# A change to a kernel

A Trainium2 kernel in raw Bass. Each change is traced through the code before it is run; then its result is given, and at the end why.

## The inputs

From the reference program:

~~~python
kernel_name = 'mk_xattn_ffn_d2_seqx_r8_6004d9'
~~~

The reference program's inputs, by name, type and shape:

~~~text
x: float32 [8, 256, 128]
ctx_1024: float32 [8, 256, 128]
mask_BxSxS2_ik1: int32 [8, 256, 256]
mask_BxS2_bf1: bool [8, 256]
L0_xattn_w_q: float32 [128, 128]
L0_xattn_w_k: float32 [128, 128]
L0_xattn_w_v: float32 [128, 128]
L0_xattn_w_o: float32 [128, 128]
L0_ffn_gate_weight: float32 [32, 128]
L0_ffn_e_score_correction_bias: float32 [32]
L0_ffn_experts_gate_up: float32 [32, 128, 128]
L0_ffn_experts_down: float32 [32, 128, 64]
L0_ffn_shared_gate_w: float32 [128, 128]
L0_ffn_shared_up_w: float32 [128, 128]
L0_ffn_shared_down_w: float32 [128, 128]
L1_xattn_ln_x_g: float32 [128]
L1_xattn_ln_x_b: float32 [128]
L1_xattn_ln_l_g: float32 [128]
L1_xattn_ln_l_b: float32 [128]
L1_xattn_qn_g: float32 [64]
L1_xattn_kn_g: float32 [64]
L1_xattn_Wq: float32 [128, 1024]
L1_xattn_Wkv: float32 [128, 2048]
L1_xattn_Wout: float32 [1024, 128]
L1_xattn_bout: float32 [128]
L1_ffn_router_w: float32 [8, 128]
L1_ffn_W1: float32 [8, 128, 512]
L1_ffn_b1: float32 [8, 512]
L1_ffn_W2: float32 [8, 512, 128]
L1_ffn_b2: float32 [8, 128]
~~~

## The kernel

This version passes the check below. Parts that the changes do not touch are left out, as marked.

~~~python
from contextlib import ExitStack
import numpy as np
import concourse.bass as bass
from concourse import mybir
F32 = mybir.dt.float32
F16 = mybir.dt.float16
BF16 = mybir.dt.bfloat16
I32 = mybir.dt.int32
U32 = mybir.dt.uint32
U8 = mybir.dt.uint8
ALU = mybir.AluOpType
ACT = mybir.ActivationFunctionType
AX = mybir.AxisListType
ds = bass.ds
P = 128
D = 128
B = 8
S = 256
T = B * S
NT = T // P
QT = S // P
# ... lines 22 to 28 left out
AHEAD = [(0,), (1, 2), (3,), (4, 5), (6, 7), (), (), ()]
# ... lines 30 to 36 left out
        self.engine, self.sem, self.base, self.steps = engine, sem, 0, 0
    def start(self, base):
        self.base, self.steps = base, 0
    def then(self, instruction):
        instruction.then_inc(self.sem, 1)
        self.steps += 1
        self.engine.wait_ge(self.sem, self.base + self.steps)
def bc(ap, shape, axis):
    return ap.unsqueeze(axis).to_broadcast(shape)
def layer_norm_all(dve, chain, sem_centred, sem_squared, sem_var, sem_root, src, out, squares, small, count, meanwhile=None):
    total, shift, var, inv = (small[:, i * NT:(i + 1) * NT] for i in range(4))
# ... lines 48 to 66 left out
        ins = dve.bn_stats(stats[:, t, :], src[:, t, :])
    chain.then(ins)
    for t in tiles:
        ins = dve.bn_aggr(moments[:, t, :], stats[:, t, :])
# ... lines 71 to 73 left out
        ins = dve.tensor_scalar(out[:, t, :], src[:, t, :], moments[:, t, 0:1], inv[:, t:t + 1], ALU.subtract, ALU.mult)
# ... lines 75 to 83 left out
def project_layer0(nc, io, keep):
    with ExitStack() as ctx:
        def sb(name, shape, dt):
            return ctx.enter_context(nc.sbuf_tensor(name, shape, dt))
        def sem(name):
            return ctx.enter_context(nc.semaphore(name))
# ... lines 90 to 105 left out
        x_in, ctx_in, w_in, mask_in, mask_k_in = (sem(f"a_{n}") for n in ("x_in", "ctx_in", "w_in", "mask_in", "mask_k_in"))
# ... lines 107 to 111 left out
        bank_ready, hi_done, lo_done, stored = (sem(f"a_{n}") for n in ("bank_ready", "hi_done", "lo_done", "stored"))
# ... lines 113 to 188 left out
        def _(dve):
# ... lines 190 to 200 left out
            inv = layer_norm_all(dve, chain, centred, squared, var_done, root_done, xr, nrm, squares, small, 1, split)
# ... lines 202 to 207 left out
            for n, (kind, g) in enumerate(jobs):
# ... lines 209 to 211 left out
                hi, lo = (x_hi, x_lo) if kind == "t" else (parts[:, i + (0 if kind == "q" else 2), :] for i in range(2))
# ... lines 213 to 217 left out
def load_stack(sp, io, stack, name, b, loaded):
    hi, lo = (io["parts"][i + (2 if name == "k" else 0)].rearrange("(h j) t -> j h t", j=K0)[:, :, b * S:b * S + S]
# ... lines 220 to 223 left out
def attend_layer0(nc, io, keep):
    with ExitStack() as ctx:
# ... lines 226 to 229 left out
        def sem(name):
            return ctx.enter_context(nc.semaphore("b_" + name))
# ... lines 232 to 252 left out
        scored, exp_done, hi_done, lo_done, weighed, mix_taken = (sem(n) for n in (
# ... lines 254 to 272 left out
        def _(pool):
            for buf in range(RING):
                nc.gpsimd.memset(v_cols[buf][:, :, :, K0:K0 + 1], 1.0).then_inc(ones_done, 1)
            for b in range(B):
# ... lines 277 to 279 left out
                values = v_all[:, QT * b:QT * b + QT, :].rearrange("p t (h j) -> p (t h) j", j=K0)
# ... lines 281 to 284 left out
        def _(pe):
            def row_scores_of(b, par, p):
                for qt in range(QT):
                    first = isinstance(b, int) and b == 0 and p == 0
# ... lines 289 to 335 left out
            def step(b, buf, turn=0, ahead=True, behind=True):
# ... lines 337 to 343 left out
                for p in range(NP0):
                    rows = AHEAD[p] if ahead else ()
# ... lines 346 to 419 left out
        def _(dve):
# ... lines 421 to 427 left out
            def low(b, p):
                dve.wait_ge(exp_done, b * NP0 + p + 1)
                dve.wait_ge(hi_done, b * NP0 + p + 1)
                if not (isinstance(b, int) and b == 0 and p < PBUF):
                    dve.wait_ge(weighed, b * NP0 + p - PBUF + 1)
                dve.tensor_tensor(p_lo[p % PBUF][:], probs[p % 2][:], p_hi[p % PBUF][:], ALU.subtract).then_inc(lo_done, 1)
# ... lines 434 to 443 left out
            def add(b):
                dve.wait_ge(out_ready, b + 1)
                rows = xr[:, ds(QT * b, QT), :]
                dve.tensor_tensor(rows, misc[:, S:2 * S].rearrange("p (t d) -> p t d", t=QT), rows,
                                  ALU.add).then_inc(added, 1)
            def step(b, ahead=True, behind=True):
                for p in range(NP0):
                    rows = AHEAD[p] if ahead else ()
# ... lines 452 to 479 left out
PAIRS = E0 // 2
CH = 512
NCH = T // CH
HIDDEN_SCALE = 16.0
H1 = 16
D1 = 64
HU = H1 // 2
PU = HU // 2
NK1 = 2 * S
KT = NK1 // P
# ... lines 490 to 492 left out
def experts_layer0(nc, io, keep):
    with ExitStack() as ctx:
# ... lines 495 to 498 left out
        def sem(name):
            return ctx.enter_context(nc.semaphore("c_" + name))
# ... lines 501 to 503 left out
        var, inv = sb("var", [P, NT], F32), sb("inv", [P, NT], F32)
# ... lines 505 to 507 left out
        bias = sb("bias", [P, E0], F32)
# ... lines 509 to 519 left out
        rest = sb("rest", [P, NT, E0], F32)
        total, scale = sb("total", [P, NT], F32), sb("scale", [P, NT], F32)
# ... lines 522 to 527 left out
        gated = [sb(f"gated{i}", [P, CH], F32) for i in range(2)]
        upped = [sb(f"upped{i}", [P, CH], F32) for i in range(2)]
        hidden = [sb(f"hidden{i}", [P, CH], F32) for i in range(2)]
# ... lines 531 to 533 left out
        ctx_rows, ctx_nrm = sb("ctx_rows", [P, NT, D], F32), sb("ctx_nrm", [P, NT, D], F32)
        ctx_sum, ctx_shift, ctx_var, ctx_inv = (sb(n, [P, NT], F32) for n in ("ctx_sum", "ctx_shift", "ctx_var", "ctx_inv"))
        ctx_turned, lat_turned = sb("ctx_turned", [P, T], F32), sb("lat_turned", [P, T], F32)
        wq, wkv = sb("wq", [P, H1 * D1], F32), sb("wkv", [P, 2 * H1 * D1], F32)
        wq_hi, wq_lo, wkv_hi, wkv_lo = (keep[n] for n in ("wq_hi", "wq_lo", "wkv_hi", "wkv_lo"))
        norm_w, eps = sb("norm_w", [P, 4], F32), sb("eps", [P, 1], F32)
        q_gain, k_gain = sb("q_gain", [P, D1], F32), sb("k_gain", [P, D1], F32)
        mask8, mask_bias = sb("mask8", [B, S], U8), sb("mask_bias", [B, S], F16)
        acc = psum("acc", [P, T])
        gate_ps, up_ps, weight_ps, misc = (psum(n, [P, CH]) for n in ("gate_ps", "up_ps", "weight_ps", "misc"))
        ring = [gate_ps, up_ps, weight_ps, misc]
# ... lines 545 to 552 stand in the diff
        w_split, w_lo_done = sem("w_split"), sem("w_lo_done")
        h_hi_done, h_lo_done = sem("h_hi_done"), sem("h_lo_done")
        weight_banks = [weight_ps, misc]
        gate_ready, up_ready, weight_ready, gate_taken, up_taken, hidden_done, down_done = (sem(n) for n in (
            "gate_ready", "up_ready", "weight_ready", "gate_taken", "up_taken", "hidden_done", "down_done"))
# ... lines 558 to 560 left out
        def _(sp):
            sp.dma_start(gate[:], io["gate0"]).then_inc(gate_in, 16)
            sp.dma_start(bias[:], io["bias0"].partition_broadcast(P)).then_inc(bias_in, 16)
            sp.dma_start(counting[:], io["counting"].partition_broadcast(P)).then_inc(bias_in, 16)
            sp.dma_start(spread[:], io["spread0"]).then_inc(spread_in, 16)
            def load(k, par):
                sp.dma_start(w[par][:], io["w0"].rearrange("k p a d -> k p (a d)")[ds(k, 1)].rearrange("k p c -> p (k c)")
# ... lines 568 to 574 stand in the diff
            sp.dma_start(norm_w[:], io["norm_w"]).then_inc(layer1_in, 16)
            sp.dma_start(q_gain[:], io["q_gain"].partition_broadcast(P)).then_inc(layer1_in, 16)
            sp.dma_start(k_gain[:], io["k_gain"].partition_broadcast(P)).then_inc(layer1_in, 16)
            sp.dma_start(keep["bout"][:], io["bout"].partition_broadcast(P)).then_inc(keep["bout_in"], 16)
            sp.dma_start(keep["wout"][:], io["wout"]).then_inc(keep["wout_in"], 16)
            with sp.Fori(0, PAIRS // 2 - 1) as j:
# ... lines 581 to 584 left out
            sp.wait_ge(w_lo_done, 2 * (PAIRS - 1))
            load(PAIRS, 0)
            sp.wait_ge(eps_mask, 2)
            sp.dma_start(io["mask_bias"], mask_bias[:]).then_inc(mask_out, 16)
            sp.wait_ge(mask_out, 16)
        @block.gpsimd
        def _(pool):
            def split(j, k, par, first, end):
                if first == 0:
                    pool.wait_ge(w_in[par], 16 * (j + 1))
                if not (isinstance(k, int) and k < 2):
                    if first == 0:
                        pool.wait_ge(up_ready, NCH * (k - 1))
                    else:
                        pool.wait_ge(down_done, NCH * (k - 1))
                n = end - first
                at = 2 * k + (first > 0)
                hi, lo, whole = (x[par][:, first:end, :] for x in (w_hi, w_lo, w))
                nc.gpsimd.tensor_tensor(hi, whole, bc(nothing[:, first:end], (P, n, P), 2), ALU.add).then_inc(w_split, 1)
                pool.wait_ge(w_split, at + 1)
                nc.gpsimd.tensor_tensor(lo, whole, hi, ALU.subtract).then_inc(w_lo_done, 1)
            def low(k, c):
                n = NCH * k + c
                pool.wait_ge(h_hi_done, n + 1)
                nc.gpsimd.tensor_tensor(h_lo[c][:], hidden[c % 2][:], h_hi[c][:], ALU.subtract).then_inc(h_lo_done, 1)
# ... lines 610 to 616 stand in the diff
                pool.wait_ge(ctx_taken, 2 * g + 2)
                nc.gpsimd.tensor_tensor(keep["ctx_lo"][:, cols], ctx_turned[:, cols], keep["ctx_hi"][:, cols], ALU.subtract)
            def pair(j, k, par, also=()):
                ahead = not (isinstance(k, int) and (k == 0 or k == PAIRS))
                if ahead:
                    split(j, k + 1, 1 - par, 0, 2)
                for c in range(NCH):
                    low(k, c)
                    if c < len(also):
                        work, n = also[c]
                        work(n)
                    if ahead and c == LAG0 - 1:
                        split(j, k + 1, 1 - par, 2, 3)
            nc.gpsimd.memset(eps[:], EPS).then_inc(eps_mask, 1)
# ... lines 631 to 645 stand in the diff
            def three(out, a_hi, a_lo, b_hi, b_lo):
                pe.matmul(out, a_hi, b_hi, start=True, stop=False)
                pe.matmul(out, a_lo, b_hi, start=False, stop=False)
                return pe.matmul(out, a_hi, b_lo, start=False, stop=True)
            for g in range(4):
# ... lines 651 to 660 left out
            def down(k, par, c):
# ... lines 662 to 664 left out
                pe.wait_ge(h_lo_done, n + 1)
                first = isinstance(k, int) and k == 0
                last = isinstance(k, int) and k == PAIRS
                out = acc[:, CH * c:CH * c + CH]
                pe.matmul(out, w_hi[par][:, 2, :], h_hi[c][:], start=first, stop=False)
                pe.matmul(out, w_lo[par][:, 2, :], h_hi[c][:], start=False, stop=False)
                pe.matmul(out, w_hi[par][:, 2, :], h_lo[c][:], start=False, stop=last).then_inc(down_done, 1)
            def chunk(k, par, c, routed=True):
                n = NCH * k + c
                cols = slice(CH * c, CH * c + CH)
                first = isinstance(k, int) and k == 0 and c == 0
                if not first:
                    pe.wait_ge(gate_taken, n)
                three(gate_ps[:], w_hi[par][:, 0, :], w_lo[par][:, 0, :], x_hi[:, cols], x_lo[:, cols]).then_inc(gate_ready, 1)
# ... lines 679 to 686 stand in the diff
                for c in range(NCH):
                    chunk(k, par, c, routed)
                    if c >= LAG0:
                        down(k, par, c - LAG0)
                    elif not (isinstance(k, int) and k == 0):
# ... lines 692 to 698 stand in the diff
                    pe.wait_ge(ctx_taken, 2)
                for i in range(4):
                    mm = pe.transpose(ring[g % 3][:, P * i:P * i + P], ctx_nrm[:, 4 * g + i, :], ident32[:])
                mm.then_inc(ctx_ready, 1)
# ... lines 703 to 710 left out
            pe.wait_ge(ctx_taken, 8)
            pair(0, 1, 1)
            with pe.Fori(1, PAIRS // 2) as j:
                pair(j, 2 * j, 0)
                pair(j, 2 * j + 1, 1)
            pair(PAIRS // 2, PAIRS, 0)
            def turn_back(g):
                pe.wait_ge(y_taken, g + 1)
                for i in range(4):
# ... lines 720 to 728 stand in the diff
            turn_back(3)
            for g in range(4):
                pe.wait_ge(norm_done, 4 + g + 1)
                for i in range(4):
# ... lines 733 to 735 left out
        def _(act):
            def root(n):
                tiles = slice(4 * (n % 4), 4 * (n % 4) + 4)
                act.wait_ge(var_done, n + 1)
                act.activation(var[:, tiles], var[:, tiles], ACT.Sqrt).then_inc(root_done, 1)
# ... lines 741 to 754 stand in the diff
                n = NCH * k + c
                act.wait_ge(hidden_done, n + 1)
                if not (isinstance(k, int) and k == 0):
                    act.wait_ge(down_done, n - NCH + 1)
                act.copy(h_hi[c][:], hidden[c % 2][:]).then_inc(h_hi_done, 1)
            def silus(k):
                for c in range(NCH):
# ... lines 762 to 788 stand in the diff
                if t % 4 == 3:
                    ins.then_inc(ctx_done, 1)
            for g in range(4):
                cols = slice(CH * g, CH * g + CH)
# ... lines 793 to 810 stand in the diff
                act.mul(y_t[:, CH * g:CH * g + CH], acc[:, CH * g:CH * g + CH], 1.0 / HIDDEN_SCALE).then_inc(y_taken, 1)
            def take_latents(g):
                cols = slice(CH * g, CH * g + CH)
                act.wait_ge(turned, 4 + g + 1)
                for out in (keep["lat_hi"], lat_turned):
                    act.activation(out[:, cols], ring[g][:], ACT.Identity, bias=norm_w[:, 3:4], scale=norm_w[:, 2:3]).then_inc(hi_done, 1)
            outcome(0)
            outcome(1)
            high(PAIRS, NCH - 1)
# ... lines 820 to 830 left out
        def _(dve):
# ... lines 832 to 834 left out
            def centre(g):
                tiles = slice(4 * g, 4 * g + 4)
                statistics(dve, chain, xr, stats, moments, tiles_of(g))
                dve.tensor_scalar(var[:, tiles], moments[:, tiles, 1], EPS, None, ALU.add).then_inc(var_done, 1)
            def norm(g):
                tiles = slice(4 * g, 4 * g + 4)
                dve.wait_ge(root_done, g + 1)
                chain.then(dve.reciprocal(inv[:, tiles], var[:, tiles]))
                normed(dve, nrm, xr, moments, inv, tiles_of(g)).then_inc(norm_done, 1)
            def low(g):
                cols = slice(CH * g, CH * g + CH)
                dve.wait_ge(hi_done, g + 1)
                dve.tensor_tensor(x_lo[:, cols], ring[g][:], x_hi[:, cols], ALU.subtract).then_inc(lo_done, 1)
            centre(0)
            centre(1)
# ... lines 850 to 862 stand in the diff
            low(3)
            def hiddens(k, routed=True):
                for c in range(NCH):
# ... lines 866 to 880 stand in the diff
            hiddens(0, routed=False)
            chain.then(dve.tensor_reduce(group[:].rearrange("p t g -> p (t g)"),
                                         choice[:].rearrange("p t (g e) -> p (t g) e", g=G0), AX.X, ALU.max))
            def pick(values, n, count, out):
                for t in range(NT):
                    ins = dve.max(top[:, t, :], values[:, t, :])
                chain.then(ins)
                for t in range(NT):
                    ins = dve.max_index(top_at[:, t, :], top[:, t, :], values[:, t, :])
                chain.then(ins)
# ... lines 891 to 903 left out
            dve.wait_ge(ctx_steps, 4)
            dve.reciprocal(ctx_inv[:], ctx_var[:]).then_inc(ctx_inverse, 1)
            dve.wait_ge(ctx_inverse, 1)
            dve.tensor_tensor(ctx_shift[:], ctx_shift[:], ctx_inv[:], ALU.mult).then_inc(ctx_inverse, 1)
            chain.then(dve.tensor_tensor(combine[:], score[:], picked[:], ALU.mult))
            chain.then(dve.tensor_reduce(total[:], combine[:], AX.X, ALU.add))
            chain.then(dve.tensor_scalar(total[:], total[:], 1e-20, None, ALU.add))
            chain.then(dve.reciprocal(scale[:], total[:]))
            chain.then(dve.tensor_scalar(scale[:], scale[:], SCALE0, None, ALU.mult))
            chain.then(dve.tensor_tensor(combine[:], combine[:], bc(scale[:], (P, NT, E0), 2), ALU.mult))
            chain.then(dve.tensor_copy(parts[:, :, 0:E0], combine[:]))
# ... lines 915 to 928 stand in the diff
                dve.tensor_tensor(rows, ring[g][:].rearrange("p (t d) -> p t d", t=4), rows, ALU.add).then_inc(y_added, 1)
            def centre_latents(g):
                tiles = slice(4 * g, 4 * g + 4)
                dve.wait_ge(y_added, g + 1)
                statistics(dve, chain, xr, stats, moments, tiles_of(g))
                dve.tensor_scalar(var[:, tiles], moments[:, tiles, 1], 1.0 + EPS, EPS * EPS, ALU.mult, ALU.add).then_inc(var_done, 1)
            def norm_latents(g):
                tiles = slice(4 * g, 4 * g + 4)
                dve.wait_ge(root_done, 4 + g + 1)
                chain.then(dve.reciprocal(inv[:, tiles], var[:, tiles]))
                normed(dve, nrm, xr, moments, inv, tiles_of(g)).then_inc(norm_done, 1)
            def low_latents(g):
                cols = slice(CH * g, CH * g + CH)
                dve.wait_ge(hi_done, 4 + 2 * g + 2)
# ... lines 943 to 959 left out
KQ = [("k", t) for t in range(KT)] + [("q", t) for t in range(QT)]
# ... lines 961 to 966 left out
PLACES = KT // WIDE
# ... lines 968 to 979 left out
def plan_step(s, first, last):
# ... lines 981 to 984 left out
    for word in ORDER[p].split():
        name, at = word.rstrip("0123456789"), tuple(int(c) for c in word if c.isdigit())
# ... lines 987 to 990 left out
        elif name in ("w", "n") or word in ("L10", "L11", "P1"):
# ... lines 992 to 994 left out
        elif name in ("o", "do"):
            keep = s == 2 and not first
        else:
# ... lines 998 to 1000 left out
            elif name in ("tk", "tq", "v", "dv", "norm", "hi", "low"):
# ... lines 1002 to 1004 left out
                at += (of,)
        if keep:
            out.append(("d", (name[1:],) + at) if name in ("dk", "dq", "dv", "do") else (name,) + at)
    return out
# ... lines 1009 to 1028 stand in the diff
START = unit_start()
END = [("L", 1, x) for x in range(PLACES)] * (LOWS[1] == "V") + [("P", 1)] * (LOWS[1] == "P")
END += [("w", 0), ("w", 1), ("n",), ("a", 0), ("a", 1), ("o",), ("d", ("o",))]
def number(events, bank, counts):
    counts, out, uses = list(counts), [], {}
    for event in events:
        use = uses[event[1]] if event[0] == "d" else (bank, counts[bank])
        out.append((event, use))
        if event[0] in MISC:
# ... lines 1038 to 1046 left out
class Batch:
    def __init__(self, b, first=False, last=False):
        self.b, self.first, self.last = b, first, last
# ... lines 1050 to 1052 left out
        else:
            one, whole = totals(sum(steps_of(True, False), [])), totals(sum(steps_of(False, False), []))
# ... lines 1055 to 1061 left out
        self.end = counts
# ... lines 1063 to 1066 left out
def attend_layer1(nc, io, keep):
    with ExitStack() as ctx:
# ... lines 1069 to 1072 left out
        def sem(name):
            return ctx.enter_context(nc.semaphore("e_" + name))
# ... lines 1075 to 1080 left out
        raw = [sb(f"raw{i}", [P, 6, HU, D1], F32) for i in range(2)]
        squares = [sb(f"squares{i}", [P, HU, D1], F32) for i in range(2)]
        sum_sq = sb("sum_sq", [P, 6 * HU], F32)
        inv, newton = sb("inv", [P, 6 * HU], F32), sb("newton", [P, 6 * HU], F32)
        halved = sb("halved", [P, 6 * HU], I32)
        natural = sb("natural", [P, 6, HU, P], F16)
        probs = [sb(f"probs{i}", [P, KT, S], F32) if LOWS[i] == "P" else None for i in range(2)]
# ... lines 1088 to 1099 left out
        cleared, fixed, biased = sem("cleared"), sem("fixed"), sem("biased")
        misc_ready, misc_taken = [sem(f"misc_ready{i}") for i in range(MBANKS)], [sem(f"misc_taken{i}") for i in range(MBANKS)]
        summed_sq, inv_steps, inv_done, normed, hi_done, low_done, v_high = (sem(n) for n in (
# ... lines 1103 to 1114 left out
        def normed_at(u, j):
            return (6 + QT) * u + j + 1 + max(0, j + 1 - KT)
# ... lines 1117 to 1165 left out
        def _(pool):
            for par in range(2):
                nc.gpsimd.memset(q_high[par][:].bitcast(F32), 0.0).then_inc(cleared, 1)
                nc.gpsimd.memset(k_high[par][:].bitcast(F32), 0.0).then_inc(cleared, 1)
            pool.wait_ge(keep["bout_in"], 16)
            for g in range(4):
                rows = xr[:, 4 * g:4 * g + 4, :]
                nc.gpsimd.tensor_tensor(rows, rows, bc(keep["bout"][:], (P, 4, D), 1), ALU.add).then_inc(biased, 1)
            def norm(u, par, j):
                pool.wait_ge(inv_done, u + 1)
                nc.gpsimd.tensor_tensor(raw[par][:, j], raw[par][:, j], bc(inv[:, HU * j:HU * j + HU], (P, HU, D1), 2),
                                        ALU.mult).then_inc(normed, 1)
                if j >= KT:
                    pool.wait_ge(normed, normed_at(u, j) - 1)
                    nc.gpsimd.tensor_tensor(raw[par][:, j], raw[par][:, j], bc(keep["qk_gain"][:], (P, HU, D1), 1),
                                            ALU.mult).then_inc(normed, 1)
            def low(u, par, j):
                at = slice(D1, P) if j < KT else slice(0, D1)
                hi = slice(0, D1) if j < KT else slice(D1, P)
                pool.wait_ge(hi_done, 6 * u + j + 1)
                nc.gpsimd.tensor_tensor(natural[:, j, :, at], raw[par][:, j], natural[:, j, :, hi],
                                        ALU.subtract).then_inc(low_done, 1)
            def low_probs(q, buf, i):
# ... lines 1189 to 1198 stand in the diff
                    hf = s // PU
                    for event, use in events:
                        if event[0] == "norm":
                            norm(UB * b + hf + event[2], (hf + event[2]) % UB, event[1])
                        elif event[0] == "low":
                            low(UB * b + hf + event[2], (hf + event[2]) % UB, event[1])
# ... lines 1205 to 1211 left out
        def _(pe):
# ... lines 1213 to 1221 left out
            def shared(event, use, b, hf):
# ... lines 1223 to 1225 left out
                hi, lo = (keep["ctx_hi"], keep["ctx_lo"]) if of_ctx else (keep["lat_hi"], keep["lat_lo"])
# ... lines 1227 to 1243 left out
            def rows(q, par, p, i, qt):
# ... lines 1245 to 1250 left out
            def weigh(q, u, i, par, p):
# ... lines 1252 to 1256 left out
                for qt in range(QT):
                    at = slice(P * qt, P * qt + P)
                    out = mix[:, i, (D1 + 1) * qt:(D1 + 1) * (qt + 1)]
                    for kt in range(KT):
                        values = v_cols[par][:, kt, h, :]
                        first, last = qt == 0 and kt == 0, kt == KT - 1
# ... lines 1263 to 1281 left out
            for event, use in START_EVENTS:
# ... lines 1283 to 1287 left out
                elif name == "r":
                    i, qt, pair = event[1:]
# ... lines 1290 to 1296 left out
            def batch(bt):
                b = bt.b
                turned = None
                for s, events, _ in bt.steps():
                    hf, p = s // PU, s % PU
                    q = 2 * PU * b + s
                    for event, use in events:
# ... lines 1304 to 1322 left out
                        elif name == "s":
# ... lines 1324 to 1329 left out
                            if not (bt.first and at < SBANKS):
                                before = at - SBANKS if at >= SBANKS else (HALVES - 1 - bank) // SBANKS * SBANKS + bank - HALVES
                                pair, place = before // (2 * PLACES), before % (2 * PLACES)
# ... lines 1333 to 1356 left out
        def _(act):
# ... lines 1358 to 1441 left out
            pair = 2 * PU - 2
            for event, use in end_events():
                if event[0] == "a" and ATTENDED_BY == "A":
                    take_attended(use, pair)
                    pair += 1
        @block.vector
# ... lines 1448 to 1454 stand in the diff
                j = t + (KT if name == "q" else 0)
                dve.wait_ge(misc_taken[use[0]], use[1] + 1)
                if j == 0 and not (isinstance(u, int) and u == 0):
                    dve.wait_ge(inv_done, u)
                dve.tensor_reduce(sum_sq[:, HU * j:HU * j + HU], squares[j % 2][:], AX.X, ALU.add).then_inc(summed_sq, 1)
            def invert(u):
                dve.wait_ge(summed_sq, 6 * (u + 1))
                if not (isinstance(u, int) and u == 0):
                    dve.wait_ge(normed, (6 + QT) * u)
# ... lines 1464 to 1466 left out
                chain.then(dve.tensor_scalar(inv[:].bitcast(I32), halved[:], -1.0, RSQRT_BITS, ALU.mult, ALU.add))
                for i in range(NEWTON):
                    chain.then(dve.tensor_tensor(newton[:], inv[:], inv[:], ALU.mult))
                    chain.then(dve.scalar_tensor_tensor(out=newton[:], in0=newton[:], scalar=-0.5, in1=sum_sq[:], op0=ALU.mult, op1=ALU.mult))
                    step = dve.scalar_tensor_tensor(out=inv[:], in0=newton[:], scalar=1.5, in1=inv[:], op0=ALU.add, op1=ALU.mult)
# ... lines 1472 to 1477 stand in the diff
                cols = v_cols[par][:, event[1], :, :]
                dve.tensor_tensor(cols[:, :, D1 + 1:2 * D1 + 1], misc[bank][:].rearrange("p (h d) -> p h d", h=HU), cols[:, :, 0:D1],
                                  ALU.subtract).then_inc(misc_taken[bank], 1)
            def maximum(q, buf, i, qt):
                n = 4 * q + 2 * i + qt
                dve.wait_ge(rows_ready, n + 1)
                dve.tensor_reduce(neg_max[buf][:, 2 * i + qt:2 * i + qt + 1], row_scores[qt % RBANKS][:], AX.X, ALU.max, negate=True).then_inc(max_done, 1)
            def low_probs(q, buf, i, half, n):
                dve.wait_ge(exp_done, 2 * (PLACES * (2 * q + i) + half + 1))
                at = slice(WIDE * half, WIDE * half + WIDE)
                dve.tensor_tensor(p_lo[buf][i][:, at, :], scores[n % SBANKS][:], p_hi[buf][i][:, at, :], ALU.subtract).then_inc(lo_done[i], 1)
# ... lines 1489 to 1492 left out
            def take_turned(event, use, par):
# ... lines 1494 to 1496 left out
                dve.tensor_copy(stack[:, :, P * t:P * t + P].bitcast(F32), bank[:].rearrange("p (h t) -> p h t", h=HU)).then_inc(taken, 1)
            def take_attended(use, pair):
                bank, taken = filled(use)
                dve.tensor_copy(attended_t[:, pair, :], bank[:, 0:S]).then_inc(taken, 1)
            def scale(q, buf):
                dve.wait_ge(weighed, 2 * (q + 1))
                dve.reciprocal(inverse[:], mixed[:, :, :, D1]).then_inc(inverted, 1)
                dve.wait_ge(inverted, q + 1)
                out = attended[buf][:].rearrange("p t (i d) -> p i t d", i=2)
                dve.tensor_tensor(out, mixed[:, :, :, 0:D1], bc(inverse[:], (P, 2, QT, D1), 3), ALU.mult).then_inc(att_done, 1)
            def add(b, use):
                bank, n = use
                dve.wait_ge(misc_ready[bank], n + 1)
                rows = xr[:, ds(QT * (b - 1), QT), :]
                if b == 1:
                    dve.wait_ge(biased, 4)
                dve.tensor_tensor(rows, misc[bank][:, 0:S].rearrange("p (t d) -> p t d", t=QT), rows, ALU.add).then_inc(misc_taken[bank], 1)
            for event, use in START_EVENTS:
                name, *rest = event
                if name == "d" and rest[0][0] in ("k", "q"):
# ... lines 1517 to 1525 stand in the diff
            def batch(bt):
                b = bt.b
                for s, events, start in bt.steps():
                    hf, p = s // PU, s % PU
                    q = 2 * PU * b + s
                    u = UB * b + hf
                    for event, use in events:
                        name, *rest = event
# ... lines 1534 to 1556 left out
            pair = 2 * PU - 2
# ... lines 1558 to 1569 left out
FB = F1 // P
# ... lines 1571 to 1577 left out
def experts_layer1(nc, io, keep, out):
    with ExitStack() as ctx:
# ... lines 1580 to 1583 left out
        def sem(name):
            return ctx.enter_context(nc.semaphore("f_" + name))
# ... lines 1586 to 1612 left out
        hidden = [sb(f"hidden{i}", [P, FB, 512], F32) for i in range(2)]
# ... lines 1614 to 1623 left out
        steps, norm_done, turned, hi_done, lo_done, w_hi_done, w_lo_done = (sem(n) for n in (
            "steps", "norm_done", "turned", "hi_done", "lo_done", "w_hi_done", "w_lo_done"))
        router_split, logits_ready, shifted, powers = (sem(n) for n in ("router_split", "logits_ready", "shifted", "powers"))
        parts_done, parts_turned, parts_taken, cleared = (sem(n) for n in ("parts_done", "parts_turned", "parts_taken", "cleared"))
# ... lines 1628 to 1633 left out
        pieces = []
# ... lines 1635 to 1683 left out
        def _(pe):
# ... lines 1685 to 1762 left out
            def answers(e, buf):
                pe.wait_ge(hid_taken, FB * (NCHUNK + e))
# ... lines 1765 to 1779 left out
        def _(act):
            act.wait_ge(keep["w1_in"], 16)
            act.copy(w1_hi[:, 0], w1[:, 0]).then_inc(w_hi_done, 1)
            layer_norm_all_act(act, centred, squared, var_done, root_done, nrm, squares, small, 2)
            act.wait_ge(small_in, 64)
            act.copy(carried[:, :, D:2 * D], xr[:]).then_inc(carried_done, 1)
            act.copy(carried[:, :, 2 * D], ids[:]).then_inc(carried_done, 1)
            act.copy(w1_hi[:, 1:E1], w1[:, 1:E1]).then_inc(w_hi_done, 1)
            for g in range(4):
                act.wait_ge(turned, g + 1)
                act.copy(x_hi[:, 512 * g:512 * g + 512], hid[g][:]).then_inc(hi_done, 1)
            def relu(e, n, fb, buf, width):
                act.wait_ge(hid_ready, n + 1)
                act.activation(hidden[buf][:, fb, 0:width], hid[fb][:, 0:width], ACT.Relu,
                               bias=b1[:, ds(e * FB + fb, 1)]).then_inc(hid_taken, 1)
# ... lines 1795 to 1801 stand in the diff
                    act.wait_ge(y_ready, c - 1)
                relu(0, n, fb, c % 2, 512)
            for g in range(-(-ST // 4)):
                n = min(4, ST - 4 * g) * P
                act.wait_ge(turned, 5 + g)
                if g == 0:
                    act.wait_ge(hid_ready, FB * NCHUNK)
                act.copy(x_hi[:, 512 * g:512 * g + n], hid[g % 4][:, 0:n]).then_inc(hi_done, 1)
# ... lines 1810 to 1818 left out
        def _(dve):
            chain = Chain(dve, steps)
            inv = layer_norm_all(dve, chain, centred, squared, var_done, root_done, xr, nrm, squares, small, 2)
            dve.tensor_tensor(nrm[:], nrm[:], bc(inv, (P, NT, D), 2), ALU.mult).then_inc(norm_done, 1)
# ... lines 1823 to 1825 left out
            dve.tensor_tensor(router_lo[:], router[:], router_hi[:], ALU.subtract).then_inc(router_split, 1)
# ... lines 1827 to 1829 left out
            dve.memset(parts[:], 0.0).then_inc(cleared, 1)
# ... lines 1831 to 1842 left out
            for t in range(NT):
                ins = dve.max(top[:, t, :], logits[:, t, :])
            chain.then(ins)
            for t in range(NT):
                ins = dve.max_index(top_at[:, t, :], top[:, t, :], logits[:, t, :])
# ... lines 1848 to 1884 left out
            for n, (t, c) in enumerate(compares):
# ... lines 1886 to 1897 left out
                for cells, op, at in ops:
                    ins = dve.tensor_scalar(compared[:, n % 2, cells], bank[:, cells], mine, None, op, ALU.add, accum_out=counts[:, t, at:at + 1])
                if 0 <= own < RC:
                    ins = dve.scalar_tensor_tensor(out=tied[:], in0=bank[:, own:own + P], scalar=mine, in1=below[:],
# ... lines 1902 to 1937 left out
def build(nc, io, out):
    with ExitStack() as ctx:
        def sb(name, shape, dt):
            return ctx.enter_context(nc.sbuf_tensor(name, shape, dt))
        keep = {
            "xr": sb("xr", [P, NT, D], F32),
            "nrm": sb("nrm", [P, NT, D], F32),
            "ident32": sb("ident32", [P, P], F32),
            "ident16": sb("ident16", [P, P], F16),
            "ident_b": sb("ident_b", [P, P], BF16),
# ... lines 1948 to 1952 left out
        io["parts"] = nc.dram_tensor("parts_scratch", (4, P, T), F16, kind="Internal").ap()
        with ExitStack() as layer0:
# ... lines 1955 to 1959 left out
            keep["v_all"] = layer0.enter_context(nc.sbuf_tensor("v_all", [P, NT, D], F32))
            project_layer0(nc, io, keep)
            attend_layer0(nc, io, keep)
        io["mask_bias"] = nc.dram_tensor("mask_scratch", (B, S), F16, kind="Internal").ap()
# ... lines 1964 to 1979 left out
        io["placed"] = nc.dram_tensor("placed_scratch", (ST * P, CARRY), F32, kind="Internal").ap()
# ... lines 1981 to 1994 left out
def layout(inputs):
    a = {k: np.asarray(v) for k, v in inputs.items()}
    mask = a["mask_BxSxS2_ik1"]
    def rows(x):
# ... lines 1999 to 2033 left out
def kernel(**inputs):
# ... lines 2035 to 2038 left out
    io = {k[3:]: nc.dram_tensor(k, v.shape, mybir.dt.from_np(v.dtype), kind="ExternalInput").ap() for k, v in arrays.items()}
# ... lines 2040 to 2043 left out
~~~

## The check

Each version is built for the chip and then run in the instruction-level simulator with its race detector on. The run must end, and the outputs must be finite and agree with the reference within bounds. A version can fail by a data race, a semaphore race, a deadlock, NaN or inf, wrong values, a read of memory that it has not written, or a refusal by the build. The simulator fills memory that was never written with NaN and refuses most reads of bytes that still belong to an earlier tile. The race detector takes semaphore waits and drains, with what follows from them, as order. Queue order serves between TensorE's matmuls and transposes, except in the row-tile case below; on another engine it does not order a compute instruction's write after an earlier compute instruction's read, whatever the distance. It also counts as data races, when nothing orders them, two engines on one PSUM bank and 32-partition quadrant, reads included; two matmuls from different row tiles of one tiling mode into one bank and quadrant; and two Pool instructions in which different Q7 cores both read or both write the same 16 partitions, the cores being counted from each operand's start partition. A wait on an engine's compute instruction covers its earlier compute instructions. Most reads of SBUF or PSUM bytes last written under another tensor's name are refused, padding included.

## Change 1, to the kernel above

~~~diff
--- before.py
+++ after.py
@@ -545,8 +545,8 @@
         w_in = [sem(f"w_in{i}") for i in range(2)]
         gate_in, bias_in, spread_in = sem("gate_in"), sem("bias_in"), sem("spread_in")
         var_done, root_done = sem("var_done"), sem("root_done")
-        layer1_in, mask_out, ctx_steps, ctx_inverse, ctx_done, ctx_ready, ctx_taken, eps_mask = (sem(n) for n in (
-            "layer1_in", "mask_out", "ctx_steps", "ctx_inverse", "ctx_done", "ctx_ready", "ctx_taken", "eps_mask"))
+        ctx_in, layer1_in, mask_out, ctx_steps, ctx_inverse, ctx_done, ctx_ready, ctx_taken, eps_mask = (sem(n) for n in (
+            "ctx_in", "layer1_in", "mask_out", "ctx_steps", "ctx_inverse", "ctx_done", "ctx_ready", "ctx_taken", "eps_mask"))
         steps, norm_done, turned, hi_done, lo_done = (sem(n) for n in ("steps", "norm_done", "turned", "hi_done", "lo_done"))
         gate_split, logits_done, scored, parts_done, parts_turned, parts_taken = (sem(n) for n in (
             "gate_split", "logits_done", "scored", "parts_done", "parts_turned", "parts_taken"))
@@ -568,7 +568,7 @@
                              ).then_inc(w_in[par], 16)
             load(0, 0)
             load(1, 1)
-            sp.dma_start(ctx_rows[:], io["ctx_rows"]).then_inc(layer1_in, 16)
+            sp.dma_start(ctx_rows[:], io["ctx_rows"]).then_inc(ctx_in, 16)
             sp.dma_start(wq[:], io["wq1"]).then_inc(layer1_in, 16)
             sp.dma_start(wkv[:], io["wkv1"]).then_inc(layer1_in, 16)
             sp.dma_start(mask8[:], io["mask8"]).then_inc(layer1_in, 16)
@@ -610,7 +610,7 @@
             pieces = [(wq_lo, wq, wq_hi, 512 * n) for n in range(2)] + [(wkv_lo, wkv, wkv_hi, 512 * n) for n in range(4)]
             def weight_low(n):
                 lo, whole, hi, at = pieces[n]
-                pool.wait_ge(ctx_steps, 6)
+                pool.wait_ge(ctx_steps, 4 + n + 1)
                 nc.gpsimd.tensor_tensor(lo[:, at:at + 512], whole[:, at:at + 512], hi[:, at:at + 512], ALU.subtract)
             def context_low(g):
                 cols = slice(CH * g, CH * g + CH)
@@ -631,15 +631,15 @@
             for k in range(2):
                 split(0, k, k, 0, 2)
                 split(0, k, k, 2, 3)
-            pool.wait_ge(layer1_in, 112)
+            pool.wait_ge(layer1_in, 96)
             nc.gpsimd.tensor_scalar(mask_bias[:], mask8[:], 0.0, MASKED, ALU.is_equal, ALU.mult).then_inc(eps_mask, 1)
             pair(0, 0, 0)
             pair(1, 1, 1)
-            with pool.Fori(1, PAIRS // 2 - 1) as j:
+            with pool.Fori(1, PAIRS // 2 - 3) as j:
                 pair(j, 2 * j, 0)
                 pair(j + 1, 2 * j + 1, 1)
-            pair(PAIRS // 2 - 1, PAIRS - 2, 0, [(weight_low, n) for n in range(3)])
-            pair(PAIRS // 2, PAIRS - 1, 1, [(weight_low, n) for n in range(3, 6)])
+            for k in range(PAIRS - 6, PAIRS):
+                pair((k + 1) // 2, k, k % 2, [(weight_low, k - PAIRS + 6)])
             pair(PAIRS // 2, PAIRS, 0, [(context_low, g) for g in range(4)])
         @block.tensor
         def _(pe):
@@ -679,8 +679,11 @@
                 if routed:
                     pe.wait_ge(hidden_done, n - 1)
                     pe.matmul(weight_banks[c % 2][:], spread[:, ds(P * (k - 1), P)], combine_t[:, cols], start=True, stop=True).then_inc(weight_ready, 1)
-                if not first:
-                    pe.wait_ge(up_taken, n)
+                if isinstance(k, int) and (k == 0 or k == 1 and c == 0):
+                    if n:
+                        pe.wait_ge(hidden_done, n)
+                else:
+                    pe.wait_ge(up_taken, n - NCH)
                 three(up_ps[:], w_hi[par][:, 1, :], w_lo[par][:, 1, :], x_hi[:, cols], x_lo[:, cols]).then_inc(up_ready, 1)
             def pair(j, k, par, routed=True):
                 pe.wait_ge(w_lo_done, 2 * k + 1)
@@ -692,7 +695,7 @@
                         down(k - 1, 1 - par, NCH + c - LAG0)
             pair(0, 0, 0, routed=False)
             pe.wait_ge(gate_taken, NCH)
-            pe.wait_ge(up_taken, NCH)
+            pe.wait_ge(hidden_done, NCH)
             for g in range(4):
                 pe.wait_ge(ctx_done, g + 1)
                 if g == 3:
@@ -720,9 +723,9 @@
                     t = 4 * g + i
                     mm = pe.transpose(ring[g][:, P * i:P * i + P], y_t[:, P * t:P * t + P], ident32[:])
                 mm.then_inc(y_turned, 1)
+            turn_back(0)
             down(PAIRS, 0, NCH - 2)
-            pe.wait_ge(up_taken, NCH * (PAIRS + 1))
-            turn_back(0)
+            pe.wait_ge(up_taken, NCH * PAIRS)
             turn_back(1)
             down(PAIRS, 0, NCH - 1)
             turn_back(2)
@@ -741,14 +744,35 @@
             def take(g):
                 act.wait_ge(turned, g + 1)
                 act.copy(x_hi[:, CH * g:CH * g + CH], ring[g][:]).then_inc(hi_done, 1)
+            def context_sums(first, end):
+                for t in range(first, end):
+                    ins = act.activation(ctx_nrm[:, t, :], ctx_rows[:, t, :], ACT.Copy, accum_out=ctx_sum[:, t:t + 1])
+                if end == NT:
+                    ins.then_inc(ctx_steps, 1)
+                    act.wait_ge(ctx_steps, 1)
+                    act.mul(ctx_shift[:], ctx_sum[:], -1.0 / D).then_inc(ctx_steps, 1)
+                    act.wait_ge(ctx_steps, 2)
+            def context_squares(first, end):
+                for t in range(first, end):
+                    ins = act.activation(ctx_nrm[:, t, :], ctx_rows[:, t, :], ACT.Square, bias=ctx_shift[:, t:t + 1], accum_out=ctx_var[:, t:t + 1])
+                if end == NT:
+                    ins.then_inc(ctx_steps, 1)
+                    act.wait_ge(ctx_steps, 3)
+                    act.wait_ge(eps_mask, 1)
+                    act.activation(ctx_var[:], ctx_var[:], ACT.Sqrt, bias=eps[:], scale=1.0 / D).then_inc(ctx_steps, 1)
             root(0)
             root(1)
             root(2)
             take(0)
             take(1)
             root(3)
+            act.wait_ge(ctx_in, 16)
+            context_sums(0, 6)
             take(2)
+            context_sums(6, 10)
             take(3)
+            context_sums(10, NT)
+            context_squares(0, 4)
             act.wait_ge(logits_done, 1)
             act.activation(score[:].rearrange("p t e -> p (t e)"), misc[:], ACT.Sigmoid).then_inc(scored, 1)
             def high(k, c):
@@ -762,27 +786,15 @@
                     n = NCH * k + c
                     act.wait_ge(gate_ready, n + 1)
                     if c >= 2:
-                        act.wait_ge(up_taken, n - 1)
+                        act.wait_ge(hidden_done, n - 1)
                     act.activation(gated[c % 2][:], gate_ps[:], ACT.Silu).then_inc(gate_taken, 1)
                     if c:
                         high(k, c - 1)
+                    context_squares(4 + (3 * c + 1) // 2, 4 + (3 * c + 4) // 2)
             silus(0)
             high(0, NCH - 1)
-            act.wait_ge(layer1_in, 112)
-            for t in range(NT):
-                ins = act.activation(ctx_nrm[:, t, :], ctx_rows[:, t, :], ACT.Copy, accum_out=ctx_sum[:, t:t + 1])
-            ins.then_inc(ctx_steps, 1)
-            act.wait_ge(ctx_steps, 1)
-            act.mul(ctx_shift[:], ctx_sum[:], -1.0 / D).then_inc(ctx_steps, 1)
-            act.wait_ge(ctx_steps, 2)
-            for t in range(NT):
-                ins = act.activation(ctx_nrm[:, t, :], ctx_rows[:, t, :], ACT.Square, bias=ctx_shift[:, t:t + 1], accum_out=ctx_var[:, t:t + 1])
-            ins.then_inc(ctx_steps, 1)
-            act.wait_ge(ctx_steps, 3)
-            act.wait_ge(eps_mask, 1)
-            act.activation(ctx_var[:], ctx_var[:], ACT.Sqrt, bias=eps[:], scale=1.0 / D).then_inc(ctx_steps, 1)
-            act.copy(wq_hi[:], wq[:]).then_inc(ctx_steps, 1)
-            act.copy(wkv_hi[:], wkv[:]).then_inc(ctx_steps, 1)
+            context_squares(10, NT)
+            act.wait_ge(layer1_in, 96)
             act.wait_ge(ctx_inverse, 2)
             for t in range(NT):
                 ins = act.activation(ctx_nrm[:, t, :], ctx_rows[:, t, :], ACT.Identity, bias=ctx_shift[:, t:t + 1], scale=ctx_inv[:, t:t + 1])
@@ -793,18 +805,29 @@
                 act.wait_ge(ctx_ready, g + 1)
                 for out in (keep["ctx_hi"], ctx_turned):
                     act.activation(out[:, cols], ring[g % 3][:], ACT.Identity, bias=norm_w[:, 1:2], scale=norm_w[:, 0:1]).then_inc(ctx_taken, 1)
+            pieces = [(wq_hi, wq, 512 * n) for n in range(2)] + [(wkv_hi, wkv, 512 * n) for n in range(4)]
+            def weight_high(n):
+                hi, whole, at = pieces[n]
+                act.copy(hi[:, at:at + 512], whole[:, at:at + 512]).then_inc(ctx_steps, 1)
             def more_silus(k, first=False):
                 for c in range(NCH):
                     n = NCH * k + c
                     act.wait_ge(gate_ready, n + 1)
-                    act.wait_ge(up_taken, n - 1)
+                    if first and c < 2:
+                        act.wait_ge(hidden_done, n - 1)
+                    else:
+                        act.wait_ge(up_taken, n - 1 - NCH)
                     act.activation(gated[c % 2][:], gate_ps[:], ACT.Silu).then_inc(gate_taken, 1)
                     if c:
                         high(k, c - 1)
                     elif not first:
                         high(k - 1, NCH - 1)
+                    if isinstance(k, int):
+                        for n in range(NCH * (k - 1) + c, min(NCH * (k - 1) + c + 1, 6)):
+                            weight_high(n)
             more_silus(1, first=True)
-            with act.Fori(2, PAIRS + 1) as k:
+            more_silus(2)
+            with act.Fori(3, PAIRS + 1) as k:
                 more_silus(k)
             def outcome(g):
                 act.wait_ge(down_done, NCH * PAIRS + g + 1)
@@ -850,13 +873,13 @@
             norm(0)
             centre(2)
             norm(1)
+            low(0)
+            centre(3)
             dve.wait_ge(gate_in, 16)
             dve.tensor_copy(gate_hi[:], gate[:]).then_inc(gate_split, 1)
+            norm(2)
             dve.wait_ge(gate_split, 1)
             dve.tensor_tensor(gate_lo[:], gate[:], gate_hi[:], ALU.subtract).then_inc(gate_split, 1)
-            low(0)
-            centre(3)
-            norm(2)
             low(1)
             norm(3)
             low(2)
@@ -866,15 +889,16 @@
                     n = NCH * k + c
                     dve.wait_ge(gate_taken, n + 1)
                     dve.wait_ge(up_ready, n + 1)
-                    dve.tensor_tensor(upped[c % 2][:], up_ps[:], gated[c % 2][:], ALU.mult).then_inc(up_taken, 1)
-                    dve.wait_ge(up_taken, n + 1)
-                    if not (isinstance(k, int) and k == 0 and c < 2):
+                    if routed:
+                        dve.tensor_tensor(upped[c % 2][:], up_ps[:], gated[c % 2][:], ALU.mult).then_inc(up_taken, 1)
+                        dve.wait_ge(up_taken, n - NCH + 1)
                         dve.wait_ge(h_lo_done, n - 1)
-                    if routed:
                         dve.wait_ge(weight_ready, n - NCH + 1)
                         dve.tensor_tensor(hidden[c % 2][:], weight_banks[c % 2][:], upped[c % 2][:], ALU.mult).then_inc(hidden_done, 1)
                     else:
-                        dve.tensor_scalar(hidden[c % 2][:], upped[c % 2][:], HIDDEN_SCALE, None, ALU.mult).then_inc(hidden_done, 1)
+                        if c >= 2:
+                            dve.wait_ge(h_lo_done, n - 1)
+                        dve.scalar_tensor_tensor(hidden[c % 2][:], up_ps[:], HIDDEN_SCALE, gated[c % 2][:], ALU.mult, ALU.mult).then_inc(hidden_done, 1)
             dve.wait_ge(bias_in, 32)
             dve.wait_ge(scored, 1)
             chain.then(dve.tensor_tensor(choice[:], score[:], bc(bias[:], (P, NT, E0), 1), ALU.add))
@@ -915,14 +939,14 @@
             chain.then(dve.tensor_tensor(rest[:], combine[:], parts[:, :, 0:E0], ALU.subtract))
             chain.then(dve.tensor_copy(parts[:, :, E0:2 * E0], rest[:]))
             dve.tensor_tensor(parts[:, :, 2 * E0:3 * E0], rest[:], parts[:, :, E0:2 * E0], ALU.subtract).then_inc(parts_done, 1)
+            dve.wait_ge(layer1_in, 96)
+            chain.then(dve.tensor_tensor(keep["qk_gain"][:], q_gain[:], k_gain[:], ALU.mult))
+            chain.then(dve.tensor_scalar(keep["qk_gain"][:], keep["qk_gain"][:], D1 ** -0.5, None, ALU.mult))
             for g in range(2):
                 dve.wait_ge(parts_turned, g + 1)
                 dve.tensor_copy(combine_t[:, 8 * P * g:8 * P * g + 8 * P], misc[:].bitcast(BF16)[0:3 * E0, :]).then_inc(parts_taken, 1)
             with dve.Fori(1, PAIRS + 1) as k:
                 hiddens(k)
-            dve.wait_ge(layer1_in, 112)
-            chain.then(dve.tensor_tensor(keep["qk_gain"][:], q_gain[:], k_gain[:], ALU.mult))
-            chain.then(dve.tensor_scalar(keep["qk_gain"][:], keep["qk_gain"][:], D1 ** -0.5, None, ALU.mult))
             def add(g):
                 rows = xr[:, 4 * g:4 * g + 4, :]
                 dve.wait_ge(y_turned, g + 1)
@@ -1009,20 +1033,26 @@
 MISC = ("k", "q", "v", "tk", "tq", "o", "m", "a")
 PARTS = ("k", "q", "v", "o")
 def unit_start():
-    out = []
-    for j, (name, t) in enumerate(KQ):
+    out, turns = [], [("tk", t, 0) for t in range(KT)] + [("tq", t, 0) for t in range(QT)]
+    for name, t in KQ:
         out += [(name, t, 0), ("d", (name, t, 0))]
     out.append(("root", 0))
-    for j, (name, t) in enumerate(KQ):
-        v = [("v", j, 0)] if j < KT else []
-        out += [("norm", j, 0)] + v + [("hi", j, 0)] + [("d", e) for e in v] + [("low", j, 0)]
-        out += [(name, t, 1)]
+    for j in range(6):
+        out += [("norm", j, 0), ("hi", j, 0)]
         if j:
-            out.append(("d", KQ[j - 1] + (1,)))
-    out.append(("d", KQ[5] + (1,)))
-    out += [("tk", t, 0) for t in range(KT)] + [("tq", t, 0) for t in range(QT)]
-    out += [("r", i, qt, 0) for i in range(2) for qt in range(QT)] + [("m", 0)]
-    out += [("r", i, qt, 1) for i in range(2) for qt in range(QT)] + [("root", 1)]
+            out.append(("low", j - 1, 0))
+        if j > 1:
+            out.append(turns[j - 2])
+    one = [(name, t, 1) for name, t in KQ]
+    out += [turns[4], ("low", 5, 0), one[0], turns[5], ("d", one[0])]
+    for job in one[1:4]:
+        out += [job, ("d", job)]
+    rows = [("r", i, qt, 0) for i in range(2) for qt in range(QT)]
+    out += rows[:2] + [one[4]] + rows[2:] + [("d", one[4]), ("m", 0), one[5], ("d", one[5])]
+    values = [("v", t, 0) for t in range(KT)]
+    rows = [("r", i, qt, 1) for i in range(2) for qt in range(QT)]
+    out += rows[:1] + [("root", 1)] + rows[1:2] + [values[0], ("d", values[0])] + rows[2:3] + [values[1], ("d", values[1])] + rows[3:]
+    out += [values[2], ("d", values[2]), values[3], ("d", values[3])]
     for j in range(2):
         out += [("norm", j, 1), ("hi", j, 1), ("low", j, 1)]
     return out
@@ -1189,10 +1219,10 @@
                 pool.wait_ge(exp_done, 2 * PLACES * (2 * q + i + 1))
                 nc.gpsimd.tensor_tensor(p_lo[buf][i][:], probs[i][:], p_hi[buf][i][:], ALU.subtract).then_inc(lo_done[i], 1)
             for event, use in START_EVENTS:
-                if event[0] == "norm":
-                    norm(event[2], event[2], event[1])
-                elif event[0] == "low":
-                    low(event[2], event[2], event[1])
+                if event[0] == "norm" and event[2]:
+                    norm(1, 1, event[1])
+                elif event[0] == "low" and event[2]:
+                    low(1, 1, event[1])
             def batch(bt):
                 b = bt.b
                 for s, events, _ in bt.steps():
@@ -1448,7 +1478,6 @@
         def _(dve):
             for par in range(2):
                 dve.memset(v_cols[par][:, :, :, D1:D1 + 1], 1.0).then_inc(cleared, 1)
-            dve.wait_ge(cleared, 6)
             chain = Chain(dve, inv_steps)
             def sum_squares(event, use, u):
                 name, t, _ = event
@@ -1472,6 +1501,17 @@
                     if i < NEWTON - 1:
                         chain.then(step)
                 step.then_inc(inv_done, 1)
+            def first_norm(j):
+                dve.wait_ge(inv_done, 1)
+                dve.tensor_tensor(raw[0][:, j], raw[0][:, j], bc(inv[:, HU * j:HU * j + HU], (P, HU, D1), 2), ALU.mult).then_inc(normed, 1)
+                if j >= KT:
+                    dve.wait_ge(normed, normed_at(0, j) - 1)
+                    dve.tensor_tensor(raw[0][:, j], raw[0][:, j], bc(keep["qk_gain"][:], (P, HU, D1), 1), ALU.mult).then_inc(normed, 1)
+            def first_low(j):
+                at = slice(D1, P) if j < KT else slice(0, D1)
+                hi = slice(0, D1) if j < KT else slice(D1, P)
+                dve.wait_ge(hi_done, j + 1)
+                dve.tensor_tensor(natural[:, j, :, at], raw[0][:, j], natural[:, j, :, hi], ALU.subtract).then_inc(low_done, 1)
             def low_values(event, use, u, par):
                 bank, n = use
                 dve.wait_ge(v_high, KT * u + event[1] + 1)
@@ -1517,9 +1557,15 @@
                     sum_squares(rest[0], use, rest[0][2])
                 elif name == "root":
                     invert(event[1])
+                elif name == "norm" and event[2] == 0:
+                    first_norm(event[1])
+                elif name == "low" and event[2] == 0:
+                    first_low(event[1])
                 elif name in ("tk", "tq") and TURNED_BY == "V":
                     take_turned(event, use, 0)
                 elif name == "d" and rest[0][0] == "v":
+                    if rest[0][1] == 0:
+                        dve.wait_ge(cleared, 6)
                     low_values(rest[0], use, 0, 0)
                 elif name == "r":
                     maximum(event[3], event[3], event[1], event[2])
@@ -1795,7 +1841,7 @@
             act.wait_ge(keep["b1_in"], 16)
             relus = [p for p in pieces if p[0] == "h"]
             for n, (_, c, fb) in enumerate(relus):
-                if n == FB:
+                if n == 0:
                     act.wait_ge(shifted, 1)
                     act.activation(logits[:], logits[:], ACT.Exp).then_inc(powers, 1)
                 if c >= 2:
~~~

### Trace

1. Hunks in order.
 - `experts_layer0` semaphores and SP: `ctx_rows` moves from `layer1_in` to new `ctx_in`.
 - Pool: `weight_low(n)` waits `4 + n + 1`; `layer1_in` threshold 96; `Fori` ends earlier, and six static pairs follow.
 - PE: the `up_ps` guard uses `hidden_done` for k=0 and for the first chunk of k=1, and `up_taken` shifted by NCH afterwards; `turn_back(0)` moves ahead of `down(PAIRS, 0, NCH - 2)`.
 - ACT: context sums and squares are spread out; `weight_high` works in six pieces; gated guards change.
 - DVE: gate split moves; k=0 becomes one `scalar_tensor_tensor`; `qk_gain` moves before the loop.
 - `unit_start`: new event order.
 - `attend_layer1`: unit 0 `norm`/`low` move from Pool to DVE; `dve.wait_ge(cleared, 6)` moves to the first `("d", v 0)`.
 - `experts_layer1`: Exp moves from n == FB to n == 0.

2. `layer1_in` previously counted ctx_rows, wq, wkv, mask8, norm_w, q_gain and k_gain: 7·16 = 112. Without ctx_rows it is 96, the full total, so every wait for 96 means that all six landed. ACT waits `ctx_in, 16` before reading `ctx_rows`. SP has no printed wait ahead of that DMA.

3. Context pieces, with NCH = 2048/512 = 4. Squares cover 0–4, then for c=0..3 the ranges 4–6, 6–7, 7–9, 9–10, then 10–16: each tile once. `ctx_steps` goes 1 (sums), 2 (shift), 3 (squares), 4 (Sqrt). The squares overwrite `ctx_nrm` only after `act.wait_ge(ctx_steps, 2)`, which covers the sums. DVE's wait for 4 still precedes its change of `ctx_shift`. The eps wait is met by Pool's early memset.

4. `weight_high`: k=1 gives n=0..3; k=2 gives 4 and 5, then `range(6, 6)` and `range(7, 6)`, both empty. The inner `n` shadows the outer one, but the outer is recomputed at the next c and `high` has already run. Increments bring `ctx_steps` to 5..10, exactly Pool's `4 + n + 1`. ACT waited for 96 before reading wq and wkv.

5. Pool trip counts. `score` takes the whole of `misc` [P, 512] as NT·E0, so E0 = 32 and PAIRS = 16. `Fori(1, 5)` handles k=2..9, and the static loop k=10..15. k=10 gets j=5 and k=11 gets j=6, matching the loop's j and j+1. k=15 gets j=8, so its split waits 16·9 on `w_in[0]`; loads 0, 2, ..., 16 number nine. Closed.

6. `up_ps` reuse. For k=0, chunk n waits `hidden_done, n`, and the new fused instruction reads `up_ps` and increments that. n=4 waits `hidden_done, 4`; n=5 waits `up_taken, 1`, which is the first routed multiply. A middle n waits n−4, matching increments that start at n=4. Context transposes now wait `hidden_done, NCH`. The final `up_taken, NCH * PAIRS` is 64, the exact total.

7. `gated` reuse: n=2 waits `hidden_done` 1; n=4 waits 3; n=5 waits 4; n=6 waits `up_taken` 1, which means n=4 has read. Can `upped` be overwritten while the multiply two chunks back reads it? `up_ready, n + 1` follows PE's `pe.wait_ge(hidden_done, n - 1)`, which covers chunk n−2. The fused operation has one PSUM input and one SBUF input, and computes (up·16)·gated, the former value. `hidden` keeps its `h_lo_done, n - 1` guard.

8. PE tail: `turn_back(0)` writes `gate_ps` after `y_taken` 1. ACT's `outcome(0)` comes after the last silu and needs only `down_done` 4·16+1. With the remaining downs NCH−2 and NCH−1, that one was issued inside `pair`. ACT reaches `outcome(0)` without needing down 2, so there is no cycle. `turn_back(1)` has its `up_taken` wait.

9. DVE front: `low(0)` needs take(0), which needs norm(0) and, through root(2), centre(2); both precede it. centre(3) then feeds root(3). `gate_lo` still waits `gate_split`. Moving `qk_gain` keeps the chain's static count, since `hiddens` never uses the chain.

10. `unit_start`: the multiset of MISC events is unchanged, so the final bank and counts agree. Every `d` follows its job. `turns[j-2]` follows `low(j-2)`; `turns[5]` follows `low(5)`. `root 1` follows all six unit 1 sums and all unit 0 norms. Values 0..3 keep their order. The printed dependencies all point backwards in the list, so no cycle appears.

11. `normed` and `low_done` now have two incrementing engines. DVE makes 8 `normed` and 6 `low_done` increments for unit 0. Pool's first unit 1 norm waits `inv_done` 2, from DVE's `invert(1)`, which waits `normed` 8 and is issued after `first_low(5)`. A wait on it covers the earlier DVE work, so the increments are ordered. For j=4, `normed_at(0, 4) - 1` is 5, the value after its first multiply. `inv` is overwritten only after normed 8. `raw[0]` was filled by ACT before `misc_taken`, which `sum_squares` awaits.

12. The removed early `cleared` wait deserves suspicion. Pool zeroes `q_high` and `k_high`. Formerly Pool's own `low_done` covered those memsets for unit 0 readers, and DVE also waited for 6. Both covers are gone before the first `r` events. Does something else order PE's reads, or the writers of the high stacks, behind the memsets? The sync block, PE's row code and the head of `take_turned` are left out, and a `fixed` semaphore exists whose use is unseen. `low_values` itself writes columns beyond D1, disjoint from DVE's own memset. This stays open: a race if no omitted line waits for `cleared`.

13. `first_norm` and `first_low` use SBUF operands starting at partition 0, with the same shapes as the Pool forms. `first_low` waits `hi_done, j + 1` and writes the half of `natural` that ACT did not.

14. Exp at n=0: ACT waits `shifted` before its first relu. A cycle needs PE to require a relu before finishing the logits. The order in `pieces` is left out; the first FB hidden blocks use banks that no earlier relu has to free, so an order with logits after them still does not need a relu. No printed line shows a cycle.

15. Weighing: the counts in `experts_layer0` all close, and the two-engine semaphores are ordered through `invert(1)`. The riskiest new access is the first use of the high stacks without the DVE `cleared` wait; only an unprinted wait can close it, and a data race is the alternative. No printed line establishes a failure, so the forecast is a pass with moderate confidence.

Verdict before the run: it passes the check (chance of passing: 64 in 100).

### Result

The version passed the check.

## Why change 1 passed

A near version read memory that it had not written, or went out of bounds:

~~~text
RuntimeError: Attempt to read data for sbuf tensor c_ctx_var (id: 117) accessed memory that's potentially conflicting with
  - a_ctx_lo (line 87, 
~~~

From that version to this one:

~~~diff
--- before.py
+++ after.py
@@ -773,4 +773,5 @@
             take(3)
             context_sums(10, NT)
+            context_squares(0, 4)
             act.wait_ge(logits_done, 1)
             act.activation(score[:].rearrange("p t e -> p (t e)"), misc[:], ACT.Sigmoid).then_inc(scored, 1)
~~~

The place that the near version breaks is the coverage of `ctx_var` once the two whole loops over `NT` = 16 tiles were cut into pieces. `silus(0)` calls `context_squares(4 + (3 * c + 1) // 2, 4 + (3 * c + 4) // 2)`, which gives 4–6, 6–7, 7–9 and 9–10 for c = 0 to 3. `context_squares(10, NT)` adds 10–16. Only `context_squares(0, 4)` fills columns 0 to 3, so with it each column is written once.

With `end == NT` the whole array is read by `act.activation(ctx_var[:], ctx_var[:], ACT.Sqrt, ...)`, after `act.wait_ge(ctx_steps, 3)`. Of the squares, that wait counts only the last piece's increment, so it cannot reveal a missing piece.

The near version differs by the one line `context_squares(0, 4)`. Its message names `c_ctx_var` as the tensor read and `a_ctx_lo` as a potentially conflicting owner of the memory: four columns still held bytes of an earlier tensor. The reading instruction is likely that Sqrt, the first read of `ctx_var` in the code; the printed part of the message does not name it. The deciding rule is the check's: most reads of SBUF or PSUM bytes last written under another tensor's name are refused.

On a chip. No chip run of this version is shown, and a pass in the simulator leaves that open.

The trace in hindsight. The forecast was right. Step 3 decided it: its ranges recount to 0–4, 4–6, 6–7, 7–9, 9–10 and 10–16, each of the 16 tiles once, which is exactly what the near version lacks.



Step 12 left open whether the `q_high` and `k_high` memsets are ordered before use without the early `dve.wait_ge(cleared, 6)`. The run reports no such race, so that doubt is settled for the simulator, though the closing line is left out. Step 14 rested on the left-out order of `pieces` and on a guess about the hidden blocks' banks; the result settles it, since there was no deadlock. Step 15 ranked step 12's access as riskiest; the near version shows the context coverage to be a demonstrated one.

To carry over. When a loop over tiles is cut into pieces spread among other work, list every piece's start and end with real numbers and check that together they fill the array before the first read of the whole; a semaphore on the last piece does not show that an earlier piece exists.
